# A change to a kernel

A Trainium2 kernel in raw Bass. Each change is traced through the code before it is run; then its result is given, and at the end why.

## The inputs

From the reference program:

~~~python
kernel_name = 'mk_adaln_ffn_d1_seqx_r8_3a8685'
~~~

The reference program's inputs, by name, type and shape:

~~~text
x: float32 [32, 32, 512]
itok_B_0_23: int32 [32]
L0_cond_W: float32 [512, 512]
L0_cond_b: float32 [512]
L0_cond_lora_As: float32 [32, 512, 16]
L0_cond_lora_Bs: float32 [32, 16, 512]
L0_ffn_router_w: float32 [512, 16]
L0_ffn_router_b: float32 [16]
L0_ffn_router_bias: float32 [16]
L0_ffn_ew1: float32 [16, 512, 128]
L0_ffn_eb1: float32 [16, 128]
L0_ffn_ew2: float32 [16, 512, 128]
L0_ffn_eb2: float32 [16, 128]
L0_ffn_ew3: float32 [16, 128, 512]
L0_ffn_eb3: float32 [16, 512]
L0_ffn_sw1: float32 [512, 256]
L0_ffn_sb1: float32 [256]
L0_ffn_sw2: float32 [512, 256]
L0_ffn_sb2: float32 [256]
L0_ffn_sw3: float32 [256, 512]
L0_ffn_sb3: float32 [512]
~~~

## The kernel

This version passes the check below. Parts that the changes do not touch are left out, as marked.

~~~python
from contextlib import ExitStack
import concourse.bass as bass
from concourse import mybir
F32 = mybir.dt.float32
F32R = mybir.dt.float32r
I32 = mybir.dt.int32
U32 = mybir.dt.uint32
BF16 = mybir.dt.bfloat16
ALU = mybir.AluOpType
ACT = mybir.ActivationFunctionType
AX = mybir.AxisListType
P = 128
SEQS, SEQ_LEN, DIM = 32, 32, 512
T = SEQS * SEQ_LEN
TILES = T // P
KC = DIM // P
SLOTS, RANK = 32, 16
LORA_SCALE = 32 / RANK
SEQ_PER_GROUP = P // RANK
COLS, QUARTER = 32, P // 32
GROUPS_L = SEQS * RANK // P
GT = T // GROUPS_L
E, INTER, SHARED = 16, 128, 256
GROUPS, PER_GROUP, LIM, K = 4, 4, 2, 2
PAIRS = 4
TOP = 8
BLOCKS = (K * T + E * (P - 1)) // P
FULL = K * T // P
BPAD = 32
W12 = KC * 2 * INTER
IC = SHARED // P
HALF = T // 2
XCHUNKS = GROUPS_L + 1
WARM_UP = 16
LOW_ON_PE = (5, 6, 7)
STACK = 96
BIG = 3.0e38
UNROLL = 4
AHEAD = UNROLL + 2
XT_RING = 4
EXPERTS_PER_LOAD = 4
ARENA_KIB = 180
LOOP_END = BLOCKS - BLOCKS % UNROLL
DRAINED = BLOCKS - LOOP_END
Y_RING = UNROLL
LOOP_AT, LEFT_AT, LOW_AT = range(BPAD, BPAD + 3)
STORED_AT, LOW_STORED_AT = BPAD + 4, BPAD + 4 + Y_RING
LOW_BLOCKS = (K * T - T) // P
# ... lines 49 to 52 left out
def program(nc, x, xT, seq_slot, condWT, cond_b, lora, router_w, router_b, router_bias,
            w12, b12, w3, b3s, sw12, sb12, sw3, out):
    xt_rows = nc.dram_tensor("xt_rows", (T, DIM), F32, kind="Internal").ap()
    y_rows = nc.dram_tensor("y_rows", (K * T + BLOCKS * P, DIM), F32, kind="Internal").ap()
    with ExitStack() as ctx:
        def sb(name, shape, dt=F32):
            return ctx.enter_context(nc.sbuf_tensor(name, shape, dt))
        def sem(name):
            return ctx.enter_context(nc.semaphore(name))
        bank = [ctx.enter_context(nc.psum_tensor(f"bank{i}", [P, 512], F32)) for i in range(8)]
        rw_raw = sb("rw_raw", [P, KC, E])
        rw_split = sb("rw_split", [P, KC, 2, E], F32R)
# ... lines 65 to 77 left out
        def at(kib, name, shape, dt=F32):
            return nc.alloc_sbuf_tensor_at(name, shape, dt, offset=arena_at + kib * 1024)
# ... lines 80 to 90 left out
        w3_sb = at(64, "w3_sb", [P, E * DIM])
        xtT_split = [(at(96, "xtT_h0", [P, KC, HALF], F32R), at(104, "xtT_l0", [P, KC, HALF], F32R)),
                     (at(112, "xtT_h1", [P, KC, HALF], F32R), at(120, "xtT_l1", [P, KC, HALF], F32R))]
        b12_sb = at(96, "b12_sb", [P, E * 2 * INTER])
        x_sb = at(112, "x_sb", [P, TILES, DIM])
        sw12_split = at(128, "sw12_h", [P, 2, KC, SHARED], F32R), at(136, "sw12_l", [P, 2, KC, SHARED], F32R)
        xgT_sb = at(128, "xgT_sb", [P, 2, KC, P])
        y_ring = at(132, "y_ring01", [P, 2, DIM]), at(176, "y_ring23", [P, 2, DIM])
        pre_sb = at(136, "pre_sb", [P, 2, 2 * INTER])
        gl_sb = at(138, "gl_sb", [P, 2, INTER])
        h_sb = at(139, "h_sb", [P, 2, INTER])
        hT_sb = at(140, "hT_sb", [P, 2, P])
        sw3_raw = at(144, "sw3_raw", [P, IC, DIM])
        sw3_split = at(148, "sw3_h", [P, IC, DIM], F32R), at(144, "sw3_l", [P, IC, DIM], F32R)
        xt_ring = at(148, "xt_ring01", [P, 2, DIM]), at(176, "xt_ring23", [P, 2, DIM])
        lora_raw = at(152, "lora_raw", [P, 2, 2 * DIM])
        loraA_sb = at(160, "loraA_sb", [P, 2, KC, P])
        loraB_split = at(168, "loraB_h", [P, 2, DIM], F32R), at(172, "loraB_l", [P, 2, DIM], F32R)
        onehot_off = at(152, "onehot_off", [P, K * TILES, P], F32R)
        hsT_sb = at(160, "hsT_sb", [P, IC, T])
        hsT_split = at(152, "hsT_h", [P, IC, T], F32R), at(160, "hsT_l", [P, IC, T], F32R)
        blk_tok = at(168, "blk_tok", [P, K * TILES, BPAD], F32R)
        blk_hit = at(172, "blk_hit", [P, K * TILES, BPAD])
        selpos = at(170, "selpos", [P, K, TILES, E])
        xg_sb = at(168, "xg_sb", [P, 4, DIM])
        sg_sb = at(176, "sg_sb", [P, 2, HALF])
        ident = sb("ident", [P, P])
        ones = sb("ones", [P, P])
        upper_b = sb("upper_b", [P, P], BF16)
        ones_b = sb("ones_b", [P, P], BF16)
        lmask = sb("lmask", [P, SEQ_PER_GROUP, SEQ_LEN])
        tri16 = sb("tri16", [P, E, E])
        cols_i = sb("cols_i", [P, P], I32)
        cols = sb("cols", [P, BPAD])
        part_i = sb("part_i", [P, 1], I32)
        part16_i = sb("part16_i", [P, 1], I32)
        part16 = sb("part16", [P, 1])
        slot_no_i = sb("slot_no_i", [P, BPAD], I32)
        both = sb("both", [2 * E, E])
        slot_i = sb("slot_i", [P, GROUPS_L], I32)
        slot_f = sb("slot_f", [P, GROUPS_L])
        slot_f2 = sb("slot_f2", [P, GROUPS_L])
        lora_row = sb("lora_row", [P, GROUPS_L], I32)
        lgT = sb("lgT", [2 * E, 2 * P])
        rb_col = sb("rb_col", [2 * E, 1])
        lgs = sb("lgs", [P, TILES, E])
        ex = sb("ex", [P, TILES, E])
        sc = sb("sc", [P, TILES, E])
        sc1 = sb("sc1", [P, TILES, E])
        best = sb("best", [P, TILES, TOP])
        best_at = sb("best_at", [P, TILES, TOP], U32)
        pick = sb("pick", [P, TILES, K], U32)
        val = sb("val", [P, K, TILES])
        tmp = sb("tmp", [P, TILES, E])
        red = sb("red", [P, TILES])
        red2 = sb("red2", [P, TILES])
# ... lines 147 to 152 left out
        base = sb("base", [P, E])
# ... lines 154 to 178 left out
        slot_no = sb("slot_no", [P, BPAD])
        seq_in, small_in, x_in, b12_in, sw3_in = (
            sem("seq_in"), sem("small_in"), sem("x_in"), sem("b12_in"), sem("sw3_in"))
        condW_in = [sem(f"condW_in{k}") for k in range(KC)]
        xT_in = [sem(f"xT_in{c}") for c in range(XCHUNKS)]
        sw12_in, experts_in = sem("sw12_in"), sem("experts_in")
        lora_in = [sem(f"lora_in{g}") for g in range(GROUPS_L)]
        condW_hi, condW_done, rw_hi, rw_done = sem("condW_hi"), sem("condW_done"), sem("rw_hi"), sem("rw_done")
        xT_hi, xT_done, sw12_hi, sw12_done = sem("xT_hi"), sem("xT_done"), sem("sw12_hi"), sem("sw12_done")
        loraA_copied, loraB_hi, loraB_done = (
            sem("loraA_copied"), sem("loraB_hi"), sem("loraB_done"))
        lhT_hi, lhT_done, xtT_hi, xtT_done = sem("lhT_hi"), sem("lhT_done"), sem("xtT_hi"), sem("xtT_done")
        pool_step, consts_ready = sem("pool_step"), sem("consts_ready")
        lora_row_ready = sem("lora_row_ready")
        loraA_turned, lh_done, lh_masked = sem("loraA_turned"), sem("lh_done"), sem("lh_masked")
        cond_done, xt_ready, xt_turned = sem("cond_done"), sem("xt_ready"), sem("xt_turned")
        xt_stored = [sem(f"xt_stored{s}") for s in range(XT_RING)]
        lgT_done, lgT_copied = sem("lgT_done"), sem("lgT_copied")
        logits_done, shifted, exp_done, dve_step = sem("logits_done"), sem("shifted"), sem("exp_done"), sem("dve_step")
        chosen_ready, counts_done, ranks_done, onehots_ready, slots_done = (
            sem("chosen_ready"), sem("counts_done"), sem("ranks_done"), sem("onehots_ready"), sem("slots_done"))
        hs_hi, hs_done, sw3_hi, sw3_done = sem("hs_hi"), sem("hs_done"), sem("sw3_hi"), sem("sw3_done")
        b3s_in, b3s_hi, b3s_done, gate_ones = sem("b3s_in"), sem("b3s_hi"), sem("b3s_done"), sem("gate_ones")
        ahead_read, low_known, low_stored = sem("ahead_read"), sem("low_known"), sem("low_stored")
# ... lines 203 to 218 left out
        def xT_place(g):
            return xT_raw2 if g == 2 else xT_raw[:, g % 3]
        def xt_place(i):
            return xt_ring[i % XT_RING // 2][:, i % 2, :]
        def y_place(s):
            return y_ring[s % Y_RING // 2][:, s % 2, :]
        def stored(eng, at, least):
            return [eng.value_load(eid[0:1, at + s:at + s + 1], min_val=16 * least // Y_RING,
                                   max_val=16 * -(-BLOCKS // Y_RING)) for s in range(Y_RING)]
        def cond_bank(i):
            return bank[(0, 1, 7)[i % 3]]
        def hidden_bank(u, m):
            return bank[((7, 0), (2, 3), (1, 5), (7, 6))[u][m]]
        def shared_bank(i):
            return bank[(7, 0, 1, 2, 3, 4, 5, 6)[i]]
        def low_tiles(first, i, n=1):
            return low_sb[:, bass.ds(first + i * DIM, n * DIM)]
        def low_at(eng):
            return eng.value_load(eid[0:1, LOW_AT:LOW_AT + 1], min_val=0, max_val=UPPER_W12)
        def last_group(eng):
            return eng.value_load(eid[0:1, LOOP_AT:LOOP_AT + 1], min_val=FULL - UNROLL, max_val=LOOP_END - UNROLL)
        def blocks_left(eng):
            return eng.value_load(eid[0:1, LEFT_AT:LEFT_AT + 1], min_val=0, max_val=DRAINED)
        def each_group(eng, first, top, group):
            with eng.Fori(first, FULL, UNROLL) as b:
                group(b)
            with eng.If(top >= FULL):
                with eng.Fori(FULL, LOOP_END, UNROLL) as b:
                    with eng.If(b < top + UNROLL):
                        group(b)
        def drained(eng, left, drain):
            for n in range(1, DRAINED + 1):
                with eng.If(left == n):
                    drain(n)
        def load_experts(eng, first, last, w_sb, w):
            n, width = min(EXPERTS_PER_LOAD, last - first), w.shape[-1]
            for e in range(first, last, n):
                eng.dma_start(w_sb[:, e * width:(e + n) * width].rearrange("p (e c) -> p e c", e=n),
                              w[e:e + n].rearrange("e p c -> p e c")).then_inc(experts_in, 16)
        def xT_chunk(c):
            return (0, slice(c, c + 1)) if c < 2 else (c - 1, slice(0, 2))
        block = ctx.enter_context(nc.Block())
        @block.sync
        def _(sp):
            sp.dma_start(slot_i[:], seq_slot).then_inc(seq_in, 16)
            def load_xT(c):
                g, tiles = xT_chunk(c)
                if c == 4:
                    sp.wait_ge(xT_done, 2)
                    sp.wait_ge(lh_done, 1)
                sp.dma_start(xT_place(g)[:, tiles],
                             xT.rearrange("(g i) p k t -> g p i k t", i=2)[g][:, tiles]).then_inc(xT_in[c], 16)
# ... lines 271 to 274 left out
            sp.dma_start(condb_sb[:], cond_b.partition_broadcast(P)).then_inc(small_in, 16)
            sp.dma_start(rw_raw[:], router_w).then_inc(small_in, 16)
            sp.dma_start(rb_col[:], router_b).then_inc(small_in, 16)
            sp.dma_start(rbias_sb[:], router_bias.partition_broadcast(P)).then_inc(small_in, 16)
            sp.dma_start(sb12_sb[:], sb12).then_inc(small_in, 16)
            sp.dma_start(b3s_raw[:], b3s).then_inc(b3s_in, 16)
            load_xT(3)
            sp.wait_ge(condW_done, KC)
            sp.dma_start(sw12_raw[:], sw12).then_inc(sw12_in, 16)
            sp.dma_start(sw3_raw[:], sw3).then_inc(sw3_in, 16)
            load_xT(4)
            for i in range(TILES):
                sp.wait_ge(xt_ready, i + 1)
                sp.dma_start(xt_rows[i * P:(i + 1) * P, :], xt_place(i)).then_inc(xt_stored[i % XT_RING], 16)
                if i % 2 == 1:
                    sp.wait_ge(cond_done, i + 1)
                    load_experts(sp, E // 2 + i - 1, E // 2 + i + 1, w12_sb, w12)
            sp.wait_ge(sw12_done, 2)
            sp.wait_ge(xT_done, XCHUNKS)
            load_experts(sp, 0, E, w3_sb, w3)
            sp.wait_ge(sh_up_done, IC)
            sp.dma_start(b12_sb[:], b12.partition_broadcast(P)).then_inc(b12_in, 16)
            sp.wait_ge(sh_up_done, 2 * IC)
            for i in range(TILES):
                sp.wait_ge(y_copied, UNROLL + i)
                sp.dma_start(x_sb[:, i, :], x[i * P:(i + 1) * P, :]).then_inc(x_in, 16)
            by_tile = y_rows[0:K * T, :].rearrange("(k i p) d -> k p i d", k=K, p=P)
            sp.wait_ge(low_known, 1)
            first = low_at(sp)
            low_counts = stored(sp, LOW_STORED_AT, LOW_BLOCKS)
            counts = stored(sp, STORED_AT, FULL)
# ... lines 306 to 322 left out
        @block.gpsimd
        def _(pool):
            pool.iota(part_i[:], pattern=[[0, 1]], base=0, channel_multiplier=1).then_inc(consts_ready, 1)
            pool.iota(cols_i[:], pattern=[[1, P]], base=0, channel_multiplier=0).then_inc(consts_ready, 1)
            pool.iota(slot_no_i[:], pattern=[[P, BPAD]], base=0, channel_multiplier=1).then_inc(consts_ready, 1)
            pool.memset(ident[:], 0.0).then_inc(pool_step, 1)
            pool.memset(lmask[:], LORA_SCALE).then_inc(pool_step, 1)
            pool.memset(ones[:], 1.0).then_inc(pool_step, 1)
            pool.memset(tri16[:], 1.0).then_inc(pool_step, 1)
            pool.memset(both[:], 0.0).then_inc(pool_step, 1)
            pool.wait_ge(pool_step, 5)
            pool.affine_select(out=ident[:], in_=ident[:], compare_op=ALU.not_equal, fill=1.0, base=0,
                               pattern=[[-1, P]], channel_multiplier=1).then_inc(consts_ready, 1)
            pool.affine_select(out=lmask[:], in_=lmask[:], compare_op=ALU.is_ge, fill=0.0, base=0,
                               pattern=[[-RANK, SEQ_PER_GROUP], [0, SEQ_LEN]],
                               channel_multiplier=1).then_inc(pool_step, 1)
            pool.wait_ge(pool_step, 6)
            pool.affine_select(out=lmask[:], in_=lmask[:], compare_op=ALU.is_ge, fill=0.0, base=RANK - 1,
                               pattern=[[RANK, SEQ_PER_GROUP], [0, SEQ_LEN]],
                               channel_multiplier=-1).then_inc(pool_step, 1)
            pool.wait_ge(pool_step, 7)
            pool.tensor_tensor(lmask[:, 0:QUARTER], lmask[:, 0:QUARTER], lmask[:, QUARTER:], ALU.add).then_inc(consts_ready, 1)
            def gather_lora(g):
                if g >= 2:
                    pool.wait_ge(loraA_turned, g - 1)
                    pool.wait_ge(loraB_done, g - 1)
                pool.indirect_dma_start(lora_raw[:, g % 2, :], None, lora,
                                        bass.IndirectOffsetOnAxis(ap=lora_row[:, g:g + 1], axis=0)).then_inc(lora_in[g], 16)
            pool.wait_ge(lora_row_ready, 1)
            gather_lora(0)
            gather_lora(1)
            for e in (0, E):
                pool.affine_select(out=both[:], in_=both[:], compare_op=ALU.not_equal, fill=1.0, base=-e,
                                   pattern=[[-1, E]], channel_multiplier=1).then_inc(pool_step, 1)
                pool.wait_ge(pool_step, 8 + e // E)
            pool.affine_select(out=upper_b[:], in_=ones[:], compare_op=ALU.is_gt, fill=0.0, base=0,
                               pattern=[[1, P]], channel_multiplier=-1).then_inc(consts_ready, 1)
            pool.tensor_copy(ones_b[:], ones[:]).then_inc(consts_ready, 1)
            pool.affine_select(out=tri16[:], in_=tri16[:], compare_op=ALU.is_gt, fill=0.0, base=0,
                               pattern=[[1, E], [-1, E]], channel_multiplier=0).then_inc(consts_ready, 1)
            gather_lora(2)
            gather_lora(3)
            pool.wait_ge(logits_done, PAIRS)
            pool.memset(gate[:], 0.0).then_inc(pool_step, 1)
            pool.wait_ge(pool_step, 10)
            pool.memset(gate[:, :, E:E + 1], 1.0).then_inc(gate_ones, 1)
            pool.memset(gate[:, :, 32 + E:32 + E + 1], 1.0).then_inc(gate_ones, 1)
            by_block = [P, K * TILES, BPAD]
            pool.wait_ge(blk_hit_ready, 1)
            pool.tensor_tensor(blk_tok[:], blk_hit[:], pair_row[:].unsqueeze(2).to_broadcast(by_block), ALU.mult
                               ).then_inc(blk_tok_ready, 1)
            pool.wait_ge(slot_tok_ready, 1)
            for s in range(XT_RING):
                pool.wait_ge(xt_stored[s], 16 * TILES // XT_RING)
            def gather(b):
                if b >= 4:
                    pool.wait_ge(xg_turned, b - 3)
                pool.indirect_dma_start(xg_sb[:, b % 4, :], None, xt_rows,
                                        bass.IndirectOffsetOnAxis(ap=slot_tok[:, b:b + 1], axis=0)
                                        ).then_inc(gathered[b % 4], 16)
            def scatter(b):
                pool.wait_ge(y_copied, b + 1)
                pool.indirect_dma_start(y_rows, bass.IndirectOffsetOnAxis(ap=slot_row[:, b:b + 1], axis=0),
                                        y_place(b), None).then_inc(y_scattered[b % Y_RING], 16)
            def group(g):
                for b in range(g * UNROLL, (g + 1) * UNROLL):
                    if b + AHEAD < BPAD:
                        gather(b + AHEAD)
                    scatter(b)
# ... lines 392 to 409 left out
        def _(act):
            def hi_xT(c):
                g, tiles = xT_chunk(c)
                act.wait_ge(xT_in[c], 16)
                act.copy(xT_split[g][0][:, tiles], xT_place(g)[:, tiles]).then_inc(xT_hi, 1)
            def hi_condW(k):
                act.wait_ge(condW_in[k], 16)
                act.copy(condW_split[0][:, k, :], condW_raw[:, k, :]).then_inc(condW_hi, 1)
            def hi_lora(g):
                act.wait_ge(loraA_turned, g + 1)
                if g >= 2:
                    act.wait_ge(lh_done, g - 1)
                act.copy(loraA_sb[:, g % 2], bank[5][:].rearrange("p (k r) -> p k r", k=KC)).then_inc(loraA_copied, 1)
                if g >= 2:
                    act.wait_ge(cond_done, 2 * g - 2)
                act.copy(loraB_split[0][:, g % 2], lora_raw[:, g % 2, DIM:2 * DIM]).then_inc(loraB_hi, 1)
            def hi_lhT(g):
                act.wait_ge(lh_masked, g + 1)
                if g >= 1:
                    act.wait_ge(cond_done, 2 * g)
                act.copy(lhT_split[0][:, 0:P], lhT_sb[:, 0:P]).then_inc(lhT_hi, 1)
            def hi_xtT(i):
                act.wait_ge(xt_turned, i + 1)
                n, t = i * P // HALF, i * P % HALF
                act.copy(xtT_split[n][0][:, :, t:t + P],
                         bank[2 + i % 2][:].rearrange("p (k t) -> p k t", k=KC)).then_inc(xtT_hi, 1)
            def exps(q):
                tiles = slice(2 * q, 2 * q + 2)
                act.wait_ge(shifted, q + 1)
                act.activation(ex[:, tiles], lgs[:, tiles], ACT.Exp).then_inc(exp_done, 1)
            def copy_lgT(q):
                act.wait_ge(lgT_done, q + 1)
                act.activation(lgT[:], bank[6][0:2 * E, 0:2 * P], ACT.Identity, bias=rb_col[:, 0:1]).then_inc(lgT_copied, 1)
            for k in (0, 1, 3):
                act.dma_start(condW_raw[:, k, :], condWT[k]).then_inc(condW_in[k], 16)
            hi_condW(0)
            hi_xT(0)
            for k in range(1, KC):
                hi_condW(k)
            hi_xT(1)
            hi_xT(2)
            hi_lora(0)
            hi_lhT(0)
            for i in range(TILES):
# ... lines 454 to 467 left out
                if i in (3, 4):
                    if i == 3:
                        act.wait_ge(sw12_in, 16)
                    act.copy(sw12_split[0][:, i - 3], sw12_raw[:, i - 3]).then_inc(sw12_hi, 1)
            copy_lgT(PAIRS - 1)
            exps(PAIRS - 1)
            for s in range(2, XT_RING):
                act.wait_ge(xt_stored[s], 16 * TILES // XT_RING)
            def gate_silu(u):
                act.wait_ge(sh_gate_done, u + 1)
                if u >= 2:
                    act.wait_ge(sh_hidden, u - 1)
                act.activation(sg_sb[:, u % 2, :], hidden_bank(u, 0)[:], ACT.Silu,
                               bias=sb12_sb[:, 0, u % IC:u % IC + 1]).then_inc(sh_silu, 1)
            def hi_hs(u):
                act.wait_ge(sh_hidden, u + 1)
                n, c = u // IC, u % IC
                act.copy(hsT_split[0][:, c, n * HALF:(n + 1) * HALF], hsT_sb[:, c, n * HALF:(n + 1) * HALF]).then_inc(hs_hi, 1)
            for u in range(3):
                gate_silu(u)
            act.wait_ge(slots_done, 1)
            hi_hs(0)
            hi_hs(1)
            for s in range(2):
                act.wait_ge(xt_stored[s], 16 * TILES // XT_RING)
            act.wait_ge(sw3_in, 16)
            act.copy(sw3_split[0][:], sw3_raw[:]).then_inc(sw3_hi, 1)
            hi_hs(2)
            act.wait_ge(b3s_in, 16)
            act.copy(b3s_split[:], b3s_raw[:]).then_inc(b3s_hi, 1)
            gate_silu(3)
            def copy_xgT(b, s):
                act.wait_ge(xg_turned, b + 1)
                act.copy(xgT_sb[:, s % 2], bank[s % 2][:].rearrange("p (k t) -> p k t", k=KC)).then_inc(xgT_copied, 1)
            def silu(b, s):
                act.wait_ge(pre_ready, b + 1)
                act.activation(gl_sb[:, s % 2, :], pre_sb[:, s % 2, 0:INTER], ACT.Silu).then_inc(act_ready, 1)
            def copy_hT(b, s):
                act.wait_ge(h_turned, b + 1)
                act.copy(hT_sb[:, s % 2, :], bank[4][:, 0:P]).then_inc(hT_copied, 1)
            def steps(b, s):
                copy_hT(b, s)
                copy_xgT(b + 2, s + 2)
                silu(b + 1, s + 1)
            act.wait_ge(sh_up_done, 2 * IC)
            copy_xgT(0, 0)
            copy_xgT(1, 1)
            for n in range(2):
                act.wait_ge(gateT_done, n + 1)
                act.copy(gateT[:, n * 512:(n + 1) * 512], bank[4 + n][0:STACK, :]).then_inc(gateT_copied, 1)
            silu(0, 0)
            hi_hs(3)
            act.wait_ge(eid_ready, 1)
            top = last_group(act)
            left = blocks_left(act)
            def group(b):
                for s in range(UNROLL):
                    steps(b + s, s)
            def drain(n):
                for s in range(n):
                    copy_hT(top + (UNROLL + s), s)
                    if s + 2 < n:
                        copy_xgT(top + (UNROLL + s + 2), s + 2)
                    if s + 1 < n:
                        silu(top + (UNROLL + s + 1), s + 1)
# ... lines 533 to 537 left out
        def _(dve):
            made = [0]
            def then(ins):
                made[0] += 1
                ins.then_inc(dve_step, 1)
                dve.wait_ge(dve_step, made[0])
            def over_tiles(ap, n=TILES):
                return ap.unsqueeze(1).to_broadcast([P, n, E])
            def over_experts(ap, n=TILES):
                return ap.unsqueeze(2).to_broadcast([P, n, E])
# ... lines 548 to 552 left out
            then(dve.tensor_scalar(slot_f2[:], slot_f[:], float(RANK), None, ALU.mult))
            dve.tensor_scalar(lora_row[:], slot_f2[:], part16[:, 0:1], None, ALU.add).then_inc(lora_row_ready, 1)
            then(dve.tensor_copy(cols[:], cols_i[:, 0:BPAD]))
            then(dve.tensor_copy(slot_no[:], slot_no_i[:]))
            then(dve.tensor_scalar(pair_row[:], slot_no[:, 0:K * TILES], float(-K * T), None, ALU.add))
            def rest(lo, whole, hi, made_sem):
                dve.tensor_tensor(lo, whole, hi.bitcast(F32), ALU.subtract).then_inc(made_sem, 1)
            def lo_condW(k):
                dve.wait_ge(condW_hi, k + 1)
                rest(condW_split[1][:, k, :], condW_raw[:, k, :], condW_split[0][:, k, :], condW_done)
            def lo_xT(c):
                g, tiles = xT_chunk(c)
                hi, lo = xT_split[g]
                dve.wait_ge(xT_hi, c + 1)
                rest(lo[:, tiles], xT_place(g)[:, tiles], hi[:, tiles], xT_done)
            def lo_lora(g):
                dve.wait_ge(loraB_hi, g + 1)
                rest(loraB_split[1][:, g % 2], lora_raw[:, g % 2, DIM:2 * DIM], loraB_split[0][:, g % 2], loraB_done)
            def mask_lh(g):
                dve.wait_ge(lh_done, g + 1)
                halves = "p (h t) -> p h t"
                dve.tensor_tensor(lhT_sb[:, 0:P].rearrange(halves, h=2),
                                  bank[4][:, 0:P // 2].unsqueeze(1).to_broadcast([P, 2, P // 2]),
                                  lmask[:, 0:QUARTER].rearrange("p q r -> p (q r)").rearrange(halves, h=2), ALU.mult
                                  ).then_inc(lh_masked, 1)
                dve.wait_ge(lhT_hi, g + 1)
                rest(lhT_split[1][:, 0:P], lhT_sb[:, 0:P], lhT_split[0][:, 0:P], lhT_done)
            def lo_xtT(i):
                dve.wait_ge(xtT_hi, i + 1)
                n, t = i * P // HALF, i * P % HALF
                rest(xtT_split[n][1][:, :, t:t + P], bank[2 + i % 2][:].rearrange("p (k t) -> p k t", k=KC),
                     xtT_split[n][0][:, :, t:t + P], xtT_done)
            lg = bank[6][:, 2 * P:3 * P].rearrange("p (i e) -> p i e", e=E)
            def shift_logits(q):
                tiles = slice(2 * q, 2 * q + 2)
                dve.wait_ge(logits_done, q + 1)
                then(dve.tensor_reduce(red[:, tiles], lg[:, tiles], AX.X, ALU.max))
                dve.tensor_tensor(lgs[:, tiles], lg[:, tiles], over_experts(red[:, tiles], 2), ALU.subtract).then_inc(shifted, 1)
            def choose(q):
                tiles = slice(2 * q, 2 * q + 2)
                dve.wait_ge(exp_done, q + 1)
                then(dve.tensor_reduce(red[:, tiles], ex[:, tiles], AX.X, ALU.add))
                then(dve.reciprocal(red2[:, tiles], red[:, tiles]))
                then(dve.tensor_tensor(tmp[:, tiles], ex[:, tiles], over_experts(red2[:, tiles], 2), ALU.mult))
                then(dve.tensor_tensor(sc[:, tiles], tmp[:, tiles], over_tiles(rbias_sb[:], 2), ALU.add))
                for i in range(2 * q, 2 * q + 2):
# ... lines 599 to 608 left out
                then(dve.tensor_tensor(sel[:, :, tiles], pick[:, tiles].rearrange("p i k -> p k i").unsqueeze(3).to_broadcast(by_pick),
                                       cols_i[:, 0:E].unsqueeze(1).unsqueeze(1).to_broadcast(by_pick), ALU.is_equal))
                dve.tensor_tensor(chosen[:, tiles], sel[:, 0, tiles], sel[:, 1, tiles], ALU.add).then_inc(chosen_ready, 1)
            lo_condW(0)
            lo_xT(0)
            for k in range(1, KC):
                lo_condW(k)
            lo_xT(1)
            lo_xT(2)
            lo_lora(0)
            dve.wait_ge(consts_ready, 5)
            mask_lh(0)
            dve.wait_ge(small_in, 16 * 5)
            dve.tensor_copy(rw_split[:, :, 0, :], rw_raw[:]).then_inc(rw_hi, 1)
            dve.wait_ge(rw_hi, 1)
            rest(rw_split[:, :, 1, :], rw_raw[:], rw_split[:, :, 0, :], rw_done)
            for i in range(TILES):
                dve.wait_ge(cond_done, i + 1)
                if i >= XT_RING:
                    dve.wait_ge(xt_stored[i % XT_RING], 16 * (i // XT_RING))
                dve.tensor_tensor(xt_place(i), cond_bank(i)[:], condb_sb[:], ALU.add).then_inc(xt_ready, 1)
                if i in (3, 5, 7):
                    shift_logits((i - 3) // 2)
# ... lines 632 to 644 left out
            def hidden(u):
                dve.wait_ge(sh_up_done, u + 1)
                dve.wait_ge(sh_silu, u + 1)
                n, c = u // IC, u % IC
                dve.scalar_tensor_tensor(out=hsT_sb[:, c, n * HALF:(n + 1) * HALF], in0=hidden_bank(u, 1)[:],
                                         scalar=sb12_sb[:, 1, c:c + 1], in1=sg_sb[:, u % 2, :],
                                         op0=ALU.add, op1=ALU.mult).then_inc(sh_hidden, 1)
            dve.wait_ge(consts_ready, 8)
            choose(PAIRS - 2)
# ... lines 654 to 669 left out
            NJ = K * TILES
# ... lines 671 to 682 left out
            then(dve.tensor_copy(slot_pair[:], bank[6][:, 0:BPAD]))
            dve.tensor_scalar(slot_tok[:], slot_pair[:], T - 1, None, ALU.bitwise_and).then_inc(slot_tok_ready, 1)
            dve.wait_ge(gate_ones, 2)
            twice = gate[:, :, 0:64].rearrange("p i (m c) -> p i m c", m=2)[:, :, :, 0:E].bitcast(F32R)
# ... lines 687 to 693 left out
            then(dve.tensor_scalar(nused[:], ends[0:1, E - 1:E], 1.0 / P, None, ALU.mult))
            dve.tensor_scalar(eid[0:1, LEFT_AT:LEFT_AT + 1], nused[:], DRAINED, None, ALU.bitwise_and).then_inc(left_ready, 1)
            then(dve.tensor_scalar(ngroups[:], nused[:], LOOP_END, None, ALU.bitwise_and))
            then(dve.tensor_copy(top_f[:], ngroups[:]))
# ... lines 698 to 720 left out
            def add_bias(b, s):
                e = dve.value_load(eid[0:1, bass.ds(b, 1)], min_val=0, max_val=E - 1)
                dve.wait_ge(a_done, b + 1)
                dve.tensor_tensor(pre_sb[:, s % 2, :], bank[2 + s % 2][:, 0:2 * INTER],
                                  b12_sb[:, bass.ds(e * (2 * INTER), 2 * INTER)], ALU.add).then_inc(pre_ready, 1)
            def times_up(b, s):
                dve.wait_ge(act_ready, b + 1)
                dve.tensor_tensor(h_sb[:, s % 2, :], gl_sb[:, s % 2, :], pre_sb[:, s % 2, INTER:], ALU.mult).then_inc(h_ready, 1)
            def copy_y(b, s):
                dve.wait_ge(y_done, b + 1)
                if not (isinstance(b, int) and b < Y_RING):
                    dve.wait_ge(y_scattered[s % Y_RING], (b - s % Y_RING) * (16 // Y_RING))
                dve.tensor_copy(y_place(s), bank[5 + s % 2][:]).then_inc(y_copied, 1)
            add_bias(0, 0)
            times_up(0, 0)
            def rest_hs(u):
                dve.wait_ge(hs_hi, u + 1)
                n, c = u // IC, u % IC
                unit = (slice(None), c, slice(n * HALF, (n + 1) * HALF))
                rest(hsT_split[1][unit], hsT_sb[unit], hsT_split[0][unit], hs_done)
            def rest_sw3(c):
                dve.wait_ge(sw3_hi, 1)
                rest(sw3_split[1][:, c, :], sw3_raw[:, c, :], sw3_split[0][:, c, :], sw3_done)
            def rest_b3s():
                dve.wait_ge(b3s_hi, 1)
                dve.tensor_tensor(b3s_split[32:64, :], b3s_raw[32:64, :], b3s_split[32:64, :].bitcast(F32), ALU.subtract
                                  ).then_inc(b3s_done, 1)
# ... lines 748 to 764 left out
            def group(b):
                for s in range(UNROLL):
                    add_bias(b + (s + 1), s + 1)
                    times_up(b + (s + 1), s + 1)
                    copy_y(b + s, s)
            def drain(n):
                for s in range(n):
                    if s + 1 < n:
                        add_bias(top + (UNROLL + s + 1), s + 1)
                        times_up(top + (UNROLL + s + 1), s + 1)
                    copy_y(top + (UNROLL + s), s)
# ... lines 776 to 778 left out
            def add_shared(i, last=False):
                dve.wait_ge(shared_done, i + 1)
                ins = dve.tensor_tensor(x_sb[:, i, :], x_sb[:, i, :], shared_bank(i)[:], ALU.add)
                if last:
                    ins.then_inc(acc_done, 1)
                else:
                    ins.then_inc(acc_shared, 1)
                    dve.wait_ge(acc_shared, i + 1)
            def add_low(i):
                then(dve.scalar_tensor_tensor(out=x_sb[:, i, :], in0=low_tiles(first, i), scalar=val[:, 0, i:i + 1],
                                              in1=x_sb[:, i, :], op0=ALU.mult, op1=ALU.add))
            def add_high(i, last=True):
                dve.wait_ge(high_in[i // 2], 16)
                ins = dve.scalar_tensor_tensor(out=x_sb[:, i, :], in0=high_sb[:, i, :], scalar=val[:, 1, i:i + 1],
                                               in1=x_sb[:, i, :], op0=ALU.mult, op1=ALU.add)
                if last:
                    ins.then_inc(acc_done, 1)
                else:
                    then(ins)
# ... lines 798 to 820 left out
        def _(pe):
            def product(out, a, b, start, stop):
                for n, (p, q) in enumerate(((0, 0), (0, 1), (1, 0))):
                    mm = pe.matmul(out, a[p], b[q], start=(start and n == 0), stop=(stop and n == 2))
                return mm
            def xT_tile(k, i):
                return [part[:, i % 2, k, :] for part in xT_split[i // 2]]
            def cond_w(i, first, last):
                if first == 0:
                    pe.wait_ge(xT_done, i + 1 if i < 2 else i // 2 + 2)
                    if i >= 3:
                        pe.wait_ge(xt_ready, i - 2)
                for k in range(first, last):
                    if i == 0:
                        pe.wait_ge(condW_done, k + 1)
                    product(cond_bank(i)[:], xT_tile(k, i), [part[:, k, :] for part in condW_split],
                            start=(k == 0), stop=False)
            def turn_lora(g):
                pe.wait_ge(lora_in[g], 16)
                for k in range(KC):
                    mm = pe.transpose(bank[5][:, k * P:(k + 1) * P], lora_raw[:, g % 2, k * P:(k + 1) * P], ident[:])
                mm.then_inc(loraA_turned, 1)
            def lora_h(g):
                pe.wait_ge(loraA_copied, g + 1)
                if g == 0:
                    pe.wait_ge(xT_in[0], 16)
                pe.wait_ge(xT_in[g + 1], 16)
                for k in range(KC):
                    for c in range(QUARTER):
                        cols, t = slice(c * COLS, (c + 1) * COLS), c % 2 * P // 2
                        mm = pe.matmul(bank[4][cols, 0:P // 2], loraA_sb[:, g % 2, k, cols],
                                       xT_place(g)[:, c // 2, k, t:t + P // 2], start=(k == 0), stop=(k == KC - 1))
                mm.then_inc(lh_done, 1)
            def cond_lora(g):
                pe.wait_ge(lhT_done, g + 1)
                pe.wait_ge(loraB_done, g + 1)
                for n, (p, q) in enumerate(((0, 0), (0, 1), (1, 0))):
                    for i in range(2 * g, 2 * g + 2):
                        rows = slice(i % 2 * P // 2, (i % 2 + 1) * P // 2)
                        mm = pe.matmul(cond_bank(i)[:], lhT_split[p][rows, 0:P], loraB_split[q][rows, g % 2, :],
                                       start=False, stop=(n == 2))
                        if n == 2:
                            mm.then_inc(cond_done, 1)
            def turn_xt(i):
                pe.wait_ge(xt_ready, i + 1)
                if i >= 2:
                    pe.wait_ge(xtT_done, i - 1)
                for k in range(KC):
                    mm = pe.transpose(bank[2 + i % 2][:, k * P:(k + 1) * P], xt_place(i)[:, k * P:(k + 1) * P], ident[:])
                mm.then_inc(xt_turned, 1)
            def logits_turned(q):
                pe.wait_ge(xtT_done, 2 * q + 2)
                if q >= 1:
                    pe.wait_ge(shifted, q)
                n, t = 2 * q * P // HALF, 2 * q * P % HALF
                for k in range(KC):
                    for part in range(2):
                        mm = pe.matmul(bank[6][0:2 * E, 0:2 * P], rw_split[:, k].rearrange("p m e -> p (m e)"),
                                       xtT_split[n][part][:, k, t:t + 2 * P],
                                       start=(k == 0 and part == 0), stop=(k == KC - 1 and part == 1))
                mm.then_inc(lgT_done, 1)
            def logits(q):
                if q == 0:
                    pe.wait_ge(pool_step, 9)
                pe.wait_ge(lgT_copied, q + 1)
                for i in range(2 * q, 2 * q + 2):
                    mm = pe.matmul(bank[6][:, 2 * P + i * E:2 * P + (i + 1) * E], lgT[:, (i % 2) * P:(i % 2 + 1) * P],
                                   both[0:2 * E, :], start=True, stop=True)
                mm.then_inc(logits_done, 1)
            def shared_up(u, parts=(0, 1), first=0, last=KC):
                n, c = u // IC, u % IC
                if u == 3 and first == 0 and parts[0] == 0:
                    pe.wait_ge(sh_hidden, 1)
                for m in parts:
                    if u == 3 and m == 1:
                        pe.wait_ge(slot_tok_ready, 1)
                    for k in range(first, last):
                        mm = product(hidden_bank(u, m)[:], [part[:, m, k, c * P:(c + 1) * P] for part in sw12_split],
                                     [part[:, k, :] for part in xtT_split[n]], start=(k == 0), stop=(k == KC - 1))
                    if last == KC:
                        mm.then_inc((sh_gate_done, sh_up_done)[m], 1)
# ... lines 902 to 939 left out
            shared_up(1, (0,))
            pe.wait_ge(chosen_ready, PAIRS)
            pe.wait_ge(consts_ready, 8)
            counts = bank[6][:, 3 * P:3 * P + E]
# ... lines 944 to 965 left out
            def turn_xg(b, s):
                pe.wait_ge(gathered[s % 4], ((b - s % 4) + 4) * 4)
                for k in range(KC):
                    mm = pe.transpose(bank[s % 2][:, k * P:(k + 1) * P], xg_sb[:, s % 4, k * P:(k + 1) * P], ident[:])
                mm.then_inc(xg_turned, 1)
            def expert_of(b):
                return pe.value_load(eid[0:1, bass.ds(b, 1)], min_val=0, max_val=E - 1)
            def up(b, s, e, first, last):
                if first == 0:
                    pe.wait_ge(xgT_copied, b + 1)
                for k in range(first, last):
                    mm = pe.matmul(bank[2 + s % 2][:, 0:2 * INTER], xgT_sb[:, s % 2, k, :],
                                   w12_sb[:, bass.ds(e * W12 + k * 2 * INTER, 2 * INTER)],
                                   start=(k == 0), stop=(k == KC - 1))
                if last == KC:
                    mm.then_inc(a_done, 1)
            def turn_h(b, s):
                if isinstance(b, int) and b == 0:
                    pe.wait_ge(gateT_copied, 2)
                    pe.wait_ge(sh_hidden, 4)
                pe.wait_ge(h_ready, b + 1)
                pe.transpose(bank[4][:, 0:P], h_sb[:, s % 2, :], ident[:]).then_inc(h_turned, 1)
            def down(b, s):
                e = expert_of(b)
                pe.wait_ge(hT_copied, b + 1)
                if not (isinstance(b, int) and b < 2):
                    pe.wait_ge(y_copied, b - 1)
                pe.matmul(bank[5 + s % 2][:], hT_sb[:, s % 2, :], w3_sb[:, bass.ds(e * DIM, DIM)],
                          start=True, stop=True).then_inc(y_done, 1)
            def steps(b, s):
                e = expert_of(b + 1)
                up(b + 1, s + 1, e, 0, KC // 2)
                turn_h(b, s)
                turn_xg(b + 2, s + 2)
                up(b + 1, s + 1, e, KC // 2, KC)
                down(b, s)
# ... lines 1002 to 1023 left out
            def group(b):
                for s in range(UNROLL):
                    steps(b + s, s)
            def drain(n):
                for s in range(n):
                    b = top + (UNROLL + s)
                    if s + 1 < n:
                        e = expert_of(b + 1)
                        up(b + 1, s + 1, e, 0, KC // 2)
                    turn_h(b, s)
                    if s + 2 < n:
                        turn_xg(b + 2, s + 2)
                    if s + 1 < n:
                        up(b + 1, s + 1, e, KC // 2, KC)
                    down(b, s)
# ... lines 1039 to 1062 left out
def kernel(x, itok_B_0_23, L0_cond_W, L0_cond_b, L0_cond_lora_As, L0_cond_lora_Bs, L0_ffn_router_w,
# ... lines 1064 to 1068 left out
    def chunks(w):
        w = np.asarray(w)
        return w.reshape(-1, P, w.shape[-1]).transpose(1, 0, 2)
    xf = np.asarray(x).reshape(T, DIM)
    w12 = np.concatenate([np.asarray(L0_ffn_ew1), np.asarray(L0_ffn_ew2)], axis=-1)
    w12 = w12.reshape(E, KC, P, 2 * INTER).transpose(0, 2, 1, 3).reshape(E, P, W12)
    b3s = np.concatenate([np.asarray(L0_ffn_eb3), np.asarray(L0_ffn_sb3)[None]], axis=0)
    b3s = np.tile(np.pad(b3s, ((0, 32 - E - 1), (0, 0))), (3, 1))
    laid = {
        "x": xf,
        "xT": xf.reshape(TILES, P, KC, P).transpose(0, 3, 2, 1),
        "seq_slot": np.repeat(np.asarray(itok_B_0_23), RANK).reshape(GROUPS_L, P).T,
        "condWT": np.asarray(L0_cond_W).T.reshape(KC, P, DIM),
        "cond_b": np.asarray(L0_cond_b),
        "lora": np.concatenate([np.asarray(L0_cond_lora_As).transpose(0, 2, 1),
                                np.asarray(L0_cond_lora_Bs)], axis=-1).reshape(SLOTS * RANK, 2 * DIM),
        "router_w": chunks(L0_ffn_router_w),
        "router_b": np.concatenate([np.asarray(L0_ffn_router_b), np.zeros(E, np.float32)])[:, None],
        "router_bias": np.asarray(L0_ffn_router_bias),
        "w12": w12,
        "b12": np.concatenate([np.asarray(L0_ffn_eb1), np.asarray(L0_ffn_eb2)], axis=-1).reshape(-1),
        "w3": np.asarray(L0_ffn_ew3),
        "b3s": b3s,
        "sw12": np.stack([chunks(L0_ffn_sw1), chunks(L0_ffn_sw2)], axis=1),
        "sb12": np.stack([np.asarray(L0_ffn_sb1).reshape(IC, P).T, np.asarray(L0_ffn_sb2).reshape(IC, P).T], axis=1),
        "sw3": chunks(L0_ffn_sw3),
    }
    nc = bacc.Bacc("TRN2", target_bir_lowering=False, num_devices=1)
    arrays, args = {}, []
    for name, a in laid.items():
        a = np.ascontiguousarray(a)
        arrays[f"in_{name}"] = a
        args.append(nc.dram_tensor(f"in_{name}", a.shape, mybir.dt.from_np(a.dtype), kind="ExternalInput").ap())
    args.append(nc.dram_tensor("out_0", (T, DIM), F32, kind="ExternalOutput").ap())
# ... lines 1103 to 1106 left out
~~~

## The check

Each version is built for the chip and then run in the instruction-level simulator with its race detector on. The run must end, and the outputs must be finite and agree with the reference within bounds. A version can fail by a data race, a semaphore race, a deadlock, NaN or inf, wrong values, a read of memory that it has not written, or a refusal by the build. The simulator fills memory that was never written with NaN and refuses most reads of bytes that still belong to an earlier tile. The race detector takes semaphore waits and drains, with what follows from them, as order. Queue order serves between TensorE's matmuls and transposes, except in the row-tile case below; on another engine it does not order a compute instruction's write after an earlier compute instruction's read, whatever the distance. It also counts as data races, when nothing orders them, two engines on one PSUM bank and 32-partition quadrant, reads included; two matmuls from different row tiles of one tiling mode into one bank and quadrant; and two Pool instructions in which different Q7 cores both read or both write the same 16 partitions, the cores being counted from each operand's start partition. A wait on an engine's compute instruction covers its earlier compute instructions. Most reads of SBUF or PSUM bytes last written under another tensor's name are refused, padding included.

## Change 1, to the kernel above

~~~diff
--- before.py
+++ after.py
@@ -100,6 +100,7 @@
         gl_sb = at(138, "gl_sb", [P, 2, INTER])
         h_sb = at(139, "h_sb", [P, 2, INTER])
         hT_sb = at(140, "hT_sb", [P, 2, P])
+        xtT_whole = at(144, "xtT_whole", [P, 2, KC, P])
         sw3_raw = at(144, "sw3_raw", [P, IC, DIM])
         sw3_split = at(148, "sw3_h", [P, IC, DIM], F32R), at(144, "sw3_l", [P, IC, DIM], F32R)
         xt_ring = at(148, "xt_ring01", [P, 2, DIM]), at(176, "xt_ring23", [P, 2, DIM])
@@ -126,13 +127,13 @@
         part16_i = sb("part16_i", [P, 1], I32)
         part16 = sb("part16", [P, 1])
         slot_no_i = sb("slot_no_i", [P, BPAD], I32)
-        both = sb("both", [2 * E, E])
+        both = sb("both", [P, E])
         slot_i = sb("slot_i", [P, GROUPS_L], I32)
         slot_f = sb("slot_f", [P, GROUPS_L])
         slot_f2 = sb("slot_f2", [P, GROUPS_L])
         lora_row = sb("lora_row", [P, GROUPS_L], I32)
-        lgT = sb("lgT", [2 * E, 2 * P])
-        rb_col = sb("rb_col", [2 * E, 1])
+        lgT = sb("lgT", [P, 2 * P])
+        rb_col = sb("rb_col", [P, 1])
         lgs = sb("lgs", [P, TILES, E])
         ex = sb("ex", [P, TILES, E])
         sc = sb("sc", [P, TILES, E])
@@ -185,8 +186,8 @@
         lora_in = [sem(f"lora_in{g}") for g in range(GROUPS_L)]
         condW_hi, condW_done, rw_hi, rw_done = sem("condW_hi"), sem("condW_done"), sem("rw_hi"), sem("rw_done")
         xT_hi, xT_done, sw12_hi, sw12_done = sem("xT_hi"), sem("xT_done"), sem("sw12_hi"), sem("sw12_done")
-        loraA_copied, loraB_hi, loraB_done = (
-            sem("loraA_copied"), sem("loraB_hi"), sem("loraB_done"))
+        loraA_copied, both_ready, xt_whole, loraB_hi, loraB_done = (
+            sem("loraA_copied"), sem("both_ready"), sem("xt_whole"), sem("loraB_hi"), sem("loraB_done"))
         lhT_hi, lhT_done, xtT_hi, xtT_done = sem("lhT_hi"), sem("lhT_done"), sem("xtT_hi"), sem("xtT_done")
         pool_step, consts_ready = sem("pool_step"), sem("consts_ready")
         lora_row_ready = sem("lora_row_ready")
@@ -281,7 +282,6 @@
             load_xT(3)
             sp.wait_ge(condW_done, KC)
             sp.dma_start(sw12_raw[:], sw12).then_inc(sw12_in, 16)
-            sp.dma_start(sw3_raw[:], sw3).then_inc(sw3_in, 16)
             load_xT(4)
             for i in range(TILES):
                 sp.wait_ge(xt_ready, i + 1)
@@ -292,6 +292,9 @@
             sp.wait_ge(sw12_done, 2)
             sp.wait_ge(xT_done, XCHUNKS)
             load_experts(sp, 0, E, w3_sb, w3)
+            sp.wait_ge(lgT_done, PAIRS)
+            sp.wait_ge(xtT_done, TILES)
+            sp.dma_start(sw3_raw[:], sw3).then_inc(sw3_in, 16)
             sp.wait_ge(sh_up_done, IC)
             sp.dma_start(b12_sb[:], b12.partition_broadcast(P)).then_inc(b12_in, 16)
             sp.wait_ge(sh_up_done, 2 * IC)
@@ -329,7 +332,7 @@
             pool.memset(lmask[:], LORA_SCALE).then_inc(pool_step, 1)
             pool.memset(ones[:], 1.0).then_inc(pool_step, 1)
             pool.memset(tri16[:], 1.0).then_inc(pool_step, 1)
-            pool.memset(both[:], 0.0).then_inc(pool_step, 1)
+            pool.memset(tmp[:], 0.0).then_inc(pool_step, 1)
             pool.wait_ge(pool_step, 5)
             pool.affine_select(out=ident[:], in_=ident[:], compare_op=ALU.not_equal, fill=1.0, base=0,
                                pattern=[[-1, P]], channel_multiplier=1).then_inc(consts_ready, 1)
@@ -351,10 +354,8 @@
             pool.wait_ge(lora_row_ready, 1)
             gather_lora(0)
             gather_lora(1)
-            for e in (0, E):
-                pool.affine_select(out=both[:], in_=both[:], compare_op=ALU.not_equal, fill=1.0, base=-e,
-                                   pattern=[[-1, E]], channel_multiplier=1).then_inc(pool_step, 1)
-                pool.wait_ge(pool_step, 8 + e // E)
+            pool.affine_select(out=tmp[:], in_=tmp[:], compare_op=ALU.not_equal, fill=1.0, base=0,
+                               pattern=[[-E, TILES], [-1, E]], channel_multiplier=1).then_inc(pool_step, 1)
             pool.affine_select(out=upper_b[:], in_=ones[:], compare_op=ALU.is_gt, fill=0.0, base=0,
                                pattern=[[1, P]], channel_multiplier=-1).then_inc(consts_ready, 1)
             pool.tensor_copy(ones_b[:], ones[:]).then_inc(consts_ready, 1)
@@ -364,7 +365,7 @@
             gather_lora(3)
             pool.wait_ge(logits_done, PAIRS)
             pool.memset(gate[:], 0.0).then_inc(pool_step, 1)
-            pool.wait_ge(pool_step, 10)
+            pool.wait_ge(pool_step, 9)
             pool.memset(gate[:, :, E:E + 1], 1.0).then_inc(gate_ones, 1)
             pool.memset(gate[:, :, 32 + E:32 + E + 1], 1.0).then_inc(gate_ones, 1)
             by_block = [P, K * TILES, BPAD]
@@ -431,15 +432,19 @@
             def hi_xtT(i):
                 act.wait_ge(xt_turned, i + 1)
                 n, t = i * P // HALF, i * P % HALF
-                act.copy(xtT_split[n][0][:, :, t:t + P],
-                         bank[2 + i % 2][:].rearrange("p (k t) -> p k t", k=KC)).then_inc(xtT_hi, 1)
+                if i >= 2:
+                    act.wait_ge(lgT_done, i // 2)
+                    act.wait_ge(xtT_done, i - 1)
+                act.copy(xtT_whole[:, i % 2], bank[2 + i % 2][:].rearrange("p (k t) -> p k t", k=KC)).then_inc(xt_whole, 1)
+                act.wait_ge(xt_whole, i + 1)
+                act.copy(xtT_split[n][0][:, :, t:t + P], xtT_whole[:, i % 2]).then_inc(xtT_hi, 1)
             def exps(q):
                 tiles = slice(2 * q, 2 * q + 2)
                 act.wait_ge(shifted, q + 1)
                 act.activation(ex[:, tiles], lgs[:, tiles], ACT.Exp).then_inc(exp_done, 1)
             def copy_lgT(q):
                 act.wait_ge(lgT_done, q + 1)
-                act.activation(lgT[:], bank[6][0:2 * E, 0:2 * P], ACT.Identity, bias=rb_col[:, 0:1]).then_inc(lgT_copied, 1)
+                act.activation(lgT[:], bank[6][:, 0:2 * P], ACT.Identity, bias=rb_col[:, 0:1]).then_inc(lgT_copied, 1)
             for k in (0, 1, 3):
                 act.dma_start(condW_raw[:, k, :], condWT[k]).then_inc(condW_in[k], 16)
             hi_condW(0)
@@ -490,8 +495,6 @@
             hi_hs(1)
             for s in range(2):
                 act.wait_ge(xt_stored[s], 16 * TILES // XT_RING)
-            act.wait_ge(sw3_in, 16)
-            act.copy(sw3_split[0][:], sw3_raw[:]).then_inc(sw3_hi, 1)
             hi_hs(2)
             act.wait_ge(b3s_in, 16)
             act.copy(b3s_split[:], b3s_raw[:]).then_inc(b3s_hi, 1)
@@ -517,6 +520,8 @@
                 act.copy(gateT[:, n * 512:(n + 1) * 512], bank[4 + n][0:STACK, :]).then_inc(gateT_copied, 1)
             silu(0, 0)
             hi_hs(3)
+            act.wait_ge(sw3_in, 16)
+            act.copy(sw3_split[0][:], sw3_raw[:]).then_inc(sw3_hi, 1)
             act.wait_ge(eid_ready, 1)
             top = last_group(act)
             left = blocks_left(act)
@@ -580,8 +585,7 @@
             def lo_xtT(i):
                 dve.wait_ge(xtT_hi, i + 1)
                 n, t = i * P // HALF, i * P % HALF
-                rest(xtT_split[n][1][:, :, t:t + P], bank[2 + i % 2][:].rearrange("p (k t) -> p k t", k=KC),
-                     xtT_split[n][0][:, :, t:t + P], xtT_done)
+                rest(xtT_split[n][1][:, :, t:t + P], xtT_whole[:, i % 2], xtT_split[n][0][:, :, t:t + P], xtT_done)
             lg = bank[6][:, 2 * P:3 * P].rearrange("p (i e) -> p i e", e=E)
             def shift_logits(q):
                 tiles = slice(2 * q, 2 * q + 2)
@@ -618,6 +622,9 @@
             lo_lora(0)
             dve.wait_ge(consts_ready, 5)
             mask_lh(0)
+            dve.wait_ge(pool_step, 8)
+            dve.tensor_reduce(both[:], tmp[:].rearrange("p j e -> p e j"), AX.X, ALU.add).then_inc(both_ready, 1)
+            dve.wait_ge(both_ready, 1)
             dve.wait_ge(small_in, 16 * 5)
             dve.tensor_copy(rw_split[:, :, 0, :], rw_raw[:]).then_inc(rw_hi, 1)
             dve.wait_ge(rw_hi, 1)
@@ -864,31 +871,32 @@
             def turn_xt(i):
                 pe.wait_ge(xt_ready, i + 1)
                 if i >= 2:
-                    pe.wait_ge(xtT_done, i - 1)
+                    pe.wait_ge(xt_whole, i - 1)
                 for k in range(KC):
                     mm = pe.transpose(bank[2 + i % 2][:, k * P:(k + 1) * P], xt_place(i)[:, k * P:(k + 1) * P], ident[:])
                 mm.then_inc(xt_turned, 1)
             def logits_turned(q):
-                pe.wait_ge(xtT_done, 2 * q + 2)
+                pe.wait_ge(xt_whole, 2 * q + 2)
                 if q >= 1:
                     pe.wait_ge(shifted, q)
-                n, t = 2 * q * P // HALF, 2 * q * P % HALF
-                for k in range(KC):
-                    for part in range(2):
-                        mm = pe.matmul(bank[6][0:2 * E, 0:2 * P], rw_split[:, k].rearrange("p m e -> p (m e)"),
-                                       xtT_split[n][part][:, k, t:t + 2 * P],
-                                       start=(k == 0 and part == 0), stop=(k == KC - 1 and part == 1))
+                for i in range(2):
+                    for k in range(KC):
+                        mm = pe.matmul(bank[6][k * COLS:(k + 1) * COLS, i * P:(i + 1) * P],
+                                       rw_split[:, k].rearrange("p m e -> p (m e)").bitcast(F32), xtT_whole[:, i, k, :],
+                                       start=True, stop=True)
                 mm.then_inc(lgT_done, 1)
             def logits(q):
                 if q == 0:
-                    pe.wait_ge(pool_step, 9)
+                    pe.wait_ge(both_ready, 1)
                 pe.wait_ge(lgT_copied, q + 1)
                 for i in range(2 * q, 2 * q + 2):
                     mm = pe.matmul(bank[6][:, 2 * P + i * E:2 * P + (i + 1) * E], lgT[:, (i % 2) * P:(i % 2 + 1) * P],
-                                   both[0:2 * E, :], start=True, stop=True)
+                                   both[:], start=True, stop=True)
                 mm.then_inc(logits_done, 1)
             def shared_up(u, parts=(0, 1), first=0, last=KC):
                 n, c = u // IC, u % IC
+                if first == 0:
+                    pe.wait_ge(xtT_done, (n + 1) * TILES // 2)
                 if u == 3 and first == 0 and parts[0] == 0:
                     pe.wait_ge(sh_hidden, 1)
                 for m in parts:
@@ -1083,7 +1091,7 @@
         "lora": np.concatenate([np.asarray(L0_cond_lora_As).transpose(0, 2, 1),
                                 np.asarray(L0_cond_lora_Bs)], axis=-1).reshape(SLOTS * RANK, 2 * DIM),
         "router_w": chunks(L0_ffn_router_w),
-        "router_b": np.concatenate([np.asarray(L0_ffn_router_b), np.zeros(E, np.float32)])[:, None],
+        "router_b": np.concatenate([np.asarray(L0_ffn_router_b), np.zeros(P - E, np.float32)])[:, None],
         "router_bias": np.asarray(L0_ffn_router_bias),
         "w12": w12,
         "b12": np.concatenate([np.asarray(L0_ffn_eb1), np.asarray(L0_ffn_eb2)], axis=-1).reshape(-1),
~~~

### Trace

1. The hunks in order.
   - New `xtT_whole` at 144 KiB, `[P, 2, KC, P]`.
   - `both`, `lgT` and `rb_col` grow to 128 partitions.
   - Semaphores `both_ready` and `xt_whole` are added.
   - The sw3 load moves behind the w3 loads, with waits `lgT_done >= 4` and `xtT_done >= 8`.
   - Pool clears `tmp` instead of `both`; one `affine_select` replaces two; the gate wait goes 10 to 9.
   - `hi_xtT` copies bank to `xtT_whole`, then to the high half.
   - `copy_lgT` reads all 128 partitions of bank 6.
   - The ACT copy of sw3 moves behind `hi_hs(3)`.
   - `lo_xtT` reads `xtT_whole`. DVE reduces `tmp` into `both`.
   - `turn_xt`, `logits_turned`, `logits` and `shared_up` change waits, shapes or operands.
   - `router_b` is padded to 128.

2. Space. `xtT_whole` takes 2·4·128·4 = 4096 bytes per partition, 144 to 148 KiB, exactly `sw3_raw`. A tensor of fewer partitions already reserved its bytes on all of them, so `both`, `lgT` and `rb_col` add nothing per partition.

3. Who holds 144 KiB before `hi_xtT(0)`? Lines 80 to 90 are left out. The old sw3 DMA wrote there after `sp.wait_ge(condW_done, KC)`. The first ACT write waits `xt_turned` 1, hence `xt_ready` 1, `cond_done` 1, and `cond_w(0)`, which waits `condW_done` 1 to 4. Every condition printed for the old write also precedes the new one.

4. Who frees it for sw3? PE's last reads end with `lgT_done` 4. DVE's last read ends with `xtT_done` 8, and DVE had waited `xtT_hi` 8, which covers ACT's second copy. The SP queue waits for both values before the DMA. `sw3_raw` is then wholly written under its own name before ACT reads it.

5. Pool counts. Five memsets give 5, the lmask selects give 6 and 7, and the `tmp` select gives 8. Gate memset gives 9, matching `wait_ge(pool_step, 9)`. The `tmp` select follows `wait_ge(pool_step, 5)`, so the clear has landed. Can the gate increment satisfy DVE's wait for 8? It waits `logits_done` 4, which needs `both_ready`, which needs that DVE wait; the increments are ordered. The removed waits 8 and 9 guarded `both`; the following selects and copy read `ones` and `tri16`, complete at 5.

6. Values of `both`. The select puts 1 where p − 16j − e = 0. With j in 0..7 and e in 0..15, partition 37 has j = 2, e = 5. Reducing the view "p e j" over j gives `both[p, e]` = 1 for p mod 16 = e. DVE later writes `tmp` in `choose`; its own earlier read is closed by `dve.wait_ge(both_ready, 1)`. PE waits the same semaphore at q = 0.

7. Logits values. For each k, `rw_split[:, k]` has 32 columns, 16 high and 16 low. Output rows are 32k to 32k+31, columns 0..127 and 128..255. All 128 rows and 256 columns are written. Summing residues mod 16 adds high and low over four chunks. The bias has 16 real entries then 112 zeros, so it counts once. Both operands are F32 after the bitcast, products are at most 128 columns, and K is 128 everywhere.

8. Does `start=True` damage a sum in bank 6? It clears bits in the bank's quadrant, not data. Each chunk uses `start=True, stop=True`, and the logit columns 256..383 are also single products, so no open sum depends on the bits. The four outputs are different column tiles with one full row range, so the row-tile hazard is absent.

9. Bank 6 collisions. `logits_turned(1)` now writes all quadrants while DVE could be reading logits of pair 0. `pe.wait_ge(shifted, 1)` stands before it, and `shifted` comes from DVE's last bank read. ACT's read for q is followed by PE's `lgT_copied` q+1 wait before the next write. ACT at q+1 waits `lgT_done` q+2, after `shifted` q+1. These three accesses take turns for q = 0, 1, 2, 3. Rewriting `lgT` is likewise after the earlier `logits` reads on PE.

10. Ring of `xtT_whole`. Tiles 0 and 1 fill slots 0 and 1, and `logits_turned(0)` waits `xt_whole` 2. Tile 2 reuses slot 0 after `lgT_done` 1 and `xtT_done` 1. Tile 3 waits 1 and 2. Tile 7 waits `lgT_done` 3 and `xtT_done` 6. `xtT_done` also covers ACT's own earlier read, through `xtT_hi`. The copy-to-copy RAW on ACT is closed by `act.wait_ge(xt_whole, i + 1)`.

11. Banks 2 and 3. Only ACT reads them for turned tiles now. `turn_xt(i)` waits `xt_whole` i−1, so tile 2 waits for tile 0's bank read. `logits_turned(3)` waits `xt_whole` 8, covering the last bank reads for later PE use there. The split halves are no longer covered by that wait, so `shared_up` adds `xtT_done` 4 for n = 0 and 8 for n = 1 at `first == 0`.

12. Can the new `lgT_done` wait form a cycle? `turn_xt(4)` waits `xt_ready` 5, produced after `shift_logits(0)` on DVE, hence after `logits(0)`. So `logits_turned(0)` must precede `turn_xt(4)` on PE. `turn_xt(3)` needs only `xt_whole` 2, available without `lgT_done`. The same holds two tiles later. The `xtT_done` i−1 wait in `hi_xtT(i)` was already implied by the old `turn_xt`. One gap remains: if PE placed `cond_lora(2)` between `turn_xt(2)` and `logits_turned(0)`, and ACT placed `hi_lhT(2)` after `hi_xtT(2)`, they would block. Those orders lie in left-out lines and are not guessed.

13. Moved sw3 work. ACT waits `sw3_in` after `silu(0, 0)` and `hi_hs(3)`. SP's prerequisites, `lgT_done` 4 and `xtT_done` 8, arise from the router phase and need none of this ACT work. `rest_sw3` is defined after DVE's `times_up(0, 0)`, which already needs ACT's `silu(0, 0)`, so the later `sw3_hi` cannot withhold `act_ready` 1. The high half at 148 KiB still follows the `xt_stored` waits for slots 0 and 1. The `rest_hs`/`rest_sw3` call order is left out.

14. Weighing. The printed lines show no race, stale read or wrong sum. The riskiest new access is ACT's overwrite of an `xtT_whole` slot, closed by `act.wait_ge(lgT_done, i // 2)` with `act.wait_ge(xtT_done, i - 1)`. The remaining danger is a hang from the unseen order in the tile loops, possible but supported by no printed line. The forecast is a pass.

Verdict before the run: it passes the check (chance of passing: 75 in 100).

### Result

The version passed the check. It also gave the right result on a Trainium2 chip.

## Why change 1 passed

A near version failed with a data race:

~~~text
RaceCondition: Single-core race (core 0)
WRITE(sw3_raw_88) without proper synchronization with prior op READ(xtT_whole_87) which is DVE instruction #80, but this WRITE is only synchronized with DVE instructions through #79. The current op is SDMA packets on HWDGE queue of SP (qSPDynamicHW) engines 0,1,2,3,4,5,6,7,8,9,10,11,12,13,14,15 (#30 on engine 0).
Prior Instruction I-1236 : DVE TensorTensor wait:S[xtT_hi]>=8 out=[dt.float32r@xtT_l1_75_set+384:[[2048, 128], [512, 4], [1, 128]]] in=[dt.float32@xtT_whole_87_set+512:[[1024, 128], [1, 512]], dt.float32@xtT_h1_74_set+384:[[2048, 128], [512, 4], [1, 128]]] op=AluOpType.subtract  update:S[xtT_done]++1
[cut]
~~~

From that version to this one:

~~~diff
--- before.py
+++ after.py
@@ -294,4 +294,5 @@
             load_experts(sp, 0, E, w3_sb, w3)
             sp.wait_ge(lgT_done, PAIRS)
+            sp.wait_ge(xtT_done, TILES)
             sp.dma_start(sw3_raw[:], sw3).then_inc(sw3_in, 16)
             sp.wait_ge(sh_up_done, IC)
@@ -895,4 +896,6 @@
             def shared_up(u, parts=(0, 1), first=0, last=KC):
                 n, c = u // IC, u % IC
+                if first == 0:
+                    pe.wait_ge(xtT_done, (n + 1) * TILES // 2)
                 if u == 3 and first == 0 and parts[0] == 0:
                     pe.wait_ge(sh_hidden, 1)
~~~

`xtT_whole` and `sw3_raw` are two names for the same 4096 bytes per partition at 144 KiB, so the moved sw3 load must follow every reader of `xtT_whole`. Three engines read it. ACT reads it in its second copy in `hi_xtT`, which raises `xtT_hi` to 8. PE reads it in `logits_turned`, whose last product raises `lgT_done` to 4. DVE reads it in `lo_xtT`, whose last subtraction raises `xtT_done` to 8. `logits_turned(3)` waits `xt_whole` 8, which ACT raises before DVE subtracts, and `shifted` 3, but not `xtT_done` 8, so `lgT_done` 4 does not cover the subtraction of tile 7 on DVE.

The near version had only `sp.wait_ge(lgT_done, PAIRS)` before the DMA. Its message names exactly that pair: the SP write of `sw3_raw` against DVE #80, I-1236, which waits `xtT_hi` 8 and reads `xtT_whole` at +512, slot 1, into `xtT_l1` at +384, tile 7. The write was ordered only through DVE #79.

The added `sp.wait_ge(xtT_done, TILES)` closes it, and through `xtT_hi` 8 it also covers ACT's second copy. The deciding rule is the check's: overlapping accesses by a DMA and a compute engine, one of them a write, need an order made by semaphore waits or drains, with what follows from them. The order itself is read from the code, and the message confirms the pair. In the kernel before the change the low part read the PSUM bank, so 144 KiB held no such data.

The trace in hindsight. The forecast was right. Step 4 decided it: SP waits for both the PE reader and the DVE reader of the 144 KiB bytes. Step 14 named the slot reuse inside the ring as the riskiest access; the near run broke at the handover to `sw3_raw` instead, which step 4 had already closed.

Step 12 is false where it says "`turn_xt(3)` needs only `xt_whole` 2": it also waits `xt_ready` 4, from `pe.wait_ge(xt_ready, i + 1)`. The other recounted numbers hold.

Step 12's possible block between `cond_lora(2)` and `hi_lhT(2)` rested on left-out lines; the pass and the chip run settle that no hang occurs. Step 3 left lines 80 to 90 open and step 13 the order of `rest_hs` and `rest_sw3`; the passing check reports no fault there.

To carry over. When a load is moved onto bytes that a new buffer shares under another name, list every engine that reads the buffer and check that the load waits for each one's last read; a reader's semaphore does not cover another engine that merely shares the same producer.
